# Second GEMM phase reordered: last two first-half column jobs interleaved per token tile, three-deep final buffers, output buffers and the last weight piece moved into freed activation slots

A Trainium2 kernel in raw Bass for eight cores, reviewed for correctness before it was run.

## The reference

~~~python
import numpy as np
import jax
import jax.numpy as jnp
def _softmax(x, axis=-1):
    return jax.nn.softmax(x, axis=axis)
def _gelu(x):
    return jax.nn.gelu(x, approximate=True)
def _silu(x):
    return jax.nn.silu(x)
def _sigmoid(x):
    return jax.nn.sigmoid(x)
def _layernorm(x, axis=-1, eps=1e-5):
    m = jnp.mean(x, axis=axis, keepdims=True)
    v = jnp.var(x, axis=axis, keepdims=True)
    return (x - m) / jnp.sqrt(v + eps)
def _scatter_add(tgt, idx, src, axis=0):
    return tgt.at[idx].add(src)
def _segment_sum(src, seg, n):
    return jax.ops.segment_sum(src, seg, n)
kernel_name = 'mk_sandwich_d1_jaxref_4096_87aedc'
def setup_inputs(seed: int = 0):
    np.random.seed(seed)
    _w = jnp.asarray
    def _L0_attn_setup():
        import jax, jax.numpy as jnp
        import numpy as np
        BLOCK_H = 32
        BLOCK_W = 32
        N_FEAT = 4096
        K_FEAT = 4096
        key = jax.random.key(seed)
        k1, k2, k3 = jax.random.split(key, 3)
        data = jax.random.normal(k1, (4, 1024, K_FEAT), dtype=jnp.float32)
        weight = jax.random.normal(k2, (N_FEAT, K_FEAT), dtype=jnp.float32) * 0.02
        nb, kb = (N_FEAT // BLOCK_H, K_FEAT // BLOCK_W)
        block_pattern = jax.random.randint(k3, (nb, kb), 0, 2, dtype=jnp.int32)
        mask = jnp.repeat(jnp.repeat(block_pattern, BLOCK_H, axis=0), BLOCK_W, axis=1)
        return {'data': data, 'weight': weight, 'mask': mask}
    _L0_attn_in = _L0_attn_setup()
    def _L0_ffn_setup():
        import jax, jax.numpy as jnp
        import numpy as np
        N_EXPERTS = 28
        TOP_K = 2
        RANK = 8
        LORA_ALPHA = 16
        SCALING = LORA_ALPHA / RANK
        TEMP = 1.0
        key = jax.random.key(seed)
        ks = jax.random.split(key, 5)
        B, S, D_IN, D_OUT = (4, 2048, 4096, 4096)
        x = jax.random.normal(ks[0], (B, S, D_IN), dtype=jnp.float32)
        base_W = jax.random.normal(ks[1], (D_OUT, D_IN), dtype=jnp.float32) * (1.0 / np.sqrt(D_IN))
        gate_W = jax.random.normal(ks[2], (N_EXPERTS, D_IN), dtype=jnp.float32) * (1.0 / np.sqrt(D_IN))
        lora_A = jax.random.normal(ks[3], (N_EXPERTS, RANK, D_IN), dtype=jnp.float32) * (1.0 / np.sqrt(D_IN))
        lora_B = jax.random.normal(ks[4], (N_EXPERTS, D_OUT, RANK), dtype=jnp.float32) * 0.01
        return {'x': x, 'base_W': base_W, 'gate_W': gate_W, 'lora_A': lora_A, 'lora_B': lora_B}
    _L0_ffn_in = _L0_ffn_setup()
    _d = {
        "L0_attn_data": _L0_attn_in["data"],
        "L0_attn_weight": _L0_attn_in["weight"],
        "L0_attn_mask": _L0_attn_in["mask"],
        "L0_ffn_base_W": _L0_ffn_in["base_W"],
        "L0_ffn_gate_W": _L0_ffn_in["gate_W"],
        "L0_ffn_lora_A": _L0_ffn_in["lora_A"],
        "L0_ffn_lora_B": _L0_ffn_in["lora_B"],
    }
    _x0 = _d["L0_attn_data"]
    _d["L0_attn_data"] = jax.random.normal(jax.random.fold_in(jax.random.key(seed), 1), (1, 16384, 4096), dtype=_x0.dtype)
    del _x0
    return _d
def reference(L0_attn_data, L0_attn_weight, L0_attn_mask, L0_ffn_base_W, L0_ffn_gate_W, L0_ffn_lora_A, L0_ffn_lora_B):
    def _L0_attn_ref(data, weight, mask):
        import jax, jax.numpy as jnp
        import numpy as np
        BLOCK_H = 32
        BLOCK_W = 32
        N_FEAT = 4096
        K_FEAT = 4096
        N, K = weight.shape
        nb, kb = (N // BLOCK_H, K // BLOCK_W)
        block_mask = mask.reshape(nb, BLOCK_H, kb, BLOCK_W).astype(jnp.float32).sum(axis=(1, 3)) > 0
        elem_mask = jnp.repeat(jnp.repeat(block_mask, BLOCK_H, axis=0), BLOCK_W, axis=1)
        w_masked = weight * elem_mask.astype(weight.dtype)
        out = jnp.einsum('bsk,nk->bsn', data, w_masked)
        return out
    def _L0_ffn_ref(x, base_W, gate_W, lora_A, lora_B):
        import jax, jax.numpy as jnp
        import numpy as np
        N_EXPERTS = 28
        TOP_K = 2
        RANK = 8
        LORA_ALPHA = 16
        SCALING = LORA_ALPHA / RANK
        TEMP = 1.0
        B, S, D_in = x.shape
        xf = x.reshape(B * S, D_in)
        base = xf @ base_W.T
        logits = xf @ gate_W.T
        top_vals, top_idx = jax.lax.top_k(logits, TOP_K)
        top_probs = jax.nn.softmax(top_vals / TEMP, axis=-1)
        N = xf.shape[0]
        gate_full = jnp.zeros((N, N_EXPERTS), dtype=xf.dtype).at[jnp.arange(N)[:, None], top_idx].add(top_probs)
        h = jnp.einsum('nd,erd->ner', xf, lora_A)
        h = h * (gate_full * SCALING)[:, :, None]
        lora_out = jnp.einsum('ner,eor->no', h, lora_B)
        out = base + lora_out
        return out.reshape(B, S, -1)
    x = L0_attn_data
    x = x + _layernorm(_L0_attn_ref(_layernorm(x, axis=-1), L0_attn_weight, L0_attn_mask), axis=-1)
    x = x + _layernorm(_L0_ffn_ref(_layernorm(x, axis=-1), L0_ffn_base_W, L0_ffn_gate_W, L0_ffn_lora_A, L0_ffn_lora_B), axis=-1)
    return x
~~~

## The kernel before

This version passed the check below.

Parts that the change does not touch are left out, as marked.

~~~python
import numpy as np
import ml_dtypes
import concourse.bass as bass
import concourse.mybir as mybir
from concourse.bass_utils import run_bass_kernel_spmd
F32 = mybir.dt.float32
BF16 = mybir.dt.bfloat16
I32 = mybir.dt.int32
AF = mybir.ActivationFunctionType
ALU = mybir.AluOpType
AX = mybir.AxisListType
NEG_BIG = -1e30
EPS = 1e-5
RSQRT_SEED = 1597463007.0
D = 4096
T = 2048
NT = 16
KC = 32
SW = 512
NW = 256
NE = 28
R = 8
ER = NE * R
AGW = ER + NE
SCALING = 2.0
SLOT = 16 * SW
G0 = list(range(0, 8))
G1 = list(range(8, 16))
ALL = G0 + G1
BANKS = 8
class Job:
    def __init__(self, n0, nw, col, pieces, tiles, sub=4):
        self.n0 = n0
        self.nw = nw
        self.col = col
        self.pieces = pieces
        self.tiles = tiles
        self.subs = [tiles[i:i + sub] for i in range(0, len(tiles), sub)]
def jobs():
    a, b, n = [], [], 0
    for j in range(2):
        a.append(Job(j * NW, NW, j, [(n, 0, 32)], ALL))
        n += 1
    for w, tiles in ((1, ALL), (2, ALL), (3, ALL), (4, G0), (5, G0), (6, G0),
                     (7, ALL), (6, G1), (5, G1), (4, G1)):
        a.append(Job(w * SW, SW, w + 1, [(n, 0, 16), (n + 1, 16, 32)], tiles))
        n += 2
    ag = [n]
    n += 1
    for w, tiles in ((0, G0), (1, G0), (2, G0), (3, ALL), (4, ALL), (5, ALL),
                     (6, ALL), (7, ALL), (2, G1), (1, G1), (0, G1)):
        if w == 3:
            ag.append(n)
            n += 1
        b.append(Job(w * SW, SW, w, [(n, 0, 16), (n + 1, 16, 32)], tiles,
                     sub=1 if (w, tiles) == (0, G1) else 4))
        n += 2
    return a, ag, b
JA, AG_ITEM, JB = jobs()
NCA = 9
NCB = 8
BACKLOG = 8
FINAL_BEHIND = {10: [8], 11: [9], 12: [10], 13: [11], 14: [12], 15: [13, 14, 15]}
BEHIND = {2: [0], 3: [1], 4: [2], 5: [3, 4], 6: [5], 7: [6, 7]}
def steps():
    yield "tp", None, [0]
    for t in range(NT):
        if t + 1 < NT:
            yield "tp", None, [t + 1]
        yield "a", JA[0], [t]
        if t > BACKLOG and t % 2:
            for e in range(4):
                yield "a", JA[1], [2 * (t - BACKLOG - 1) + e]
    for job in JA[2:8]:
        for sub in job.subs:
            yield "a", job, sub
    for sub in JA[8].subs[:2]:
        yield "a", JA[8], sub
    n = 0
    for job in JA[8:]:
        for sub in job.subs[-2:]:
            yield "a", job, sub
            for t in BEHIND.get(n, []):
                yield "th", None, [t]
            n += 1
    for t in G0:
        yield "h", 0, [t]
    n = 0
    for job in JB[:4]:
        for sub in job.subs[:2]:
            if job is JB[0]:
                yield "tg", None, sub
            yield "b", job, sub
            for t in BEHIND.get(n, []):
                yield "th", None, [t + 8]
            n += 1
    for t in G1:
        yield "h", 1, [t]
    for sub in JB[3].subs[2:]:
        yield "tg", None, sub
        yield "b", JB[3], sub
    for job in JB[4:]:
        for sub in job.subs:
            yield "b", job, sub
def narrow(job):
    return job.nw == NW
def direct(job):
    return job is JB[-1]
class Count:
    def __init__(self):
        self.unit_free = []
        self.out_of = {}
        self.store_of = {}
        self.sub_done = {}
        self.item_free = {}
        self.jobs_out = {}
        self.rows_done = {}
        ev = hu = m = first = st = 0
        for kind, job, tiles in steps():
            if kind in ("tp", "th"):
                for _ in range(4):
                    ev += 1
                    self.unit_free.append(("ev", ev))
                self.rows_done[kind, tiles[0]] = ev
            elif kind == "tg":
                ev += 1
                self.unit_free.append(("ev", ev))
                for t in tiles:
                    self.rows_done[kind, t] = ev
            elif kind == "h":
                hu += 1
                self.unit_free.append(("hu", hu))
                if tiles[0] in (G0[-1], G1[-1]):
                    self.item_free[AG_ITEM[job]] = ("hs", hu)
            else:
                for t in tiles:
                    ev += 1
                    m += 1
                    self.unit_free.append(("ev", ev))
                    self.out_of[kind, job.n0, t] = ev
                    if not narrow(job) or m % 2:
                        st += 1
                    if not direct(job):
                        self.store_of[kind, t] = st - 1
                    self.sub_done[kind, t] = ev
                if tiles[-1] == job.tiles[-1]:
                    if len(job.pieces) == 2:
                        first += 1
                        self.item_free[job.pieces[0][0]] = ("ra", first)
                    self.item_free[job.pieces[-1][0]] = ("mm", m)
                    self.jobs_out[kind, job.n0, tiles[-1]] = m
CNT = Count()
def host_layouts(W, mask, baseW, gateW, loraA, loraB):
    f = np.float32
    wp = W.reshape(8, SW, 128, 32).transpose(0, 2, 3, 1)
    wtn = np.stack([wp[0][:, :, j * NW:(j + 1) * NW] for j in range(2)])
    wtw = wp[1:].reshape(7, 128, 2, 16, SW).transpose(0, 2, 1, 3, 4)
    mk = mask.reshape(8, 16, 32, 128, 32).transpose(0, 3, 1, 2, 4)
    bw = baseW.reshape(8, SW, 2, 16, 128).transpose(0, 2, 4, 3, 1)
    agf = np.concatenate([loraA.reshape(ER, D).T, gateW.T], axis=1)
    ag = agf.reshape(KC, 128, AGW).transpose(1, 0, 2)
    lbf = np.zeros((256, D), dtype=f)
    lbf[:ER] = loraB.transpose(0, 2, 1).reshape(ER, D)
    lb = lbf.reshape(2, 128, 8, SW).transpose(2, 1, 0, 3)
    idm = np.asarray(np.eye(128).astype(ml_dtypes.bfloat16))
    c = np.ascontiguousarray
    return dict(wtn=c(wtn, dtype=f).reshape(2, 128, 32 * NW),
                wtw=c(wtw, dtype=f).reshape(7, 2, 128, 16 * SW),
                mk=c(mk, dtype=np.int32).reshape(8, 128, 16 * 1024),
                bw=c(bw, dtype=f).reshape(8, 2, 128, 16 * SW),
                ag=c(ag, dtype=f).reshape(128, KC * AGW),
                lb=c(lb, dtype=f).reshape(8, 128, 2 * SW),
                id=idm)
def build(nc, io):
# ... lines 175 to 177 left out
    stg = {"a": nc.dram_tensor("stga", [NT, 128, D], BF16).ap(),
           "b": nc.dram_tensor("stgb", [NT, 128, D], BF16).ap()}
    x1s = nc.dram_tensor("x1s", [NT, 128, D], BF16).ap()
    from contextlib import ExitStack
    st_ = ExitStack()
    sb = lambda name, shape, dt: st_.enter_context(nc.sbuf_tensor(name, shape, dt))
    sem = lambda name: st_.enter_context(nc.semaphore(name))
    pair = lambda n: [sem(n + "0"), sem(n + "1")]
    xT = sb("xT", [128, NT * D], BF16)
    ring = sb("ring", [128, 3 * SLOT], BF16)
    misc = sb("misc", [128, 12288], BF16)
    evs = sb("evs", [128, 2 * 1024], BF16)
    reg = sb("reg", [128, 4096], BF16)
    ident = sb("ident", [128, 128], BF16)
    acol = sb("acol", [128, NT * NCA], F32)
    qcol = sb("qcol", [128, NT * NCA], F32)
    bm = sb("bm", [128, 128], F32)
    msum = sb("msum", [128, 128], F32)
    bst = sb("bst", [128, 48], F32)
    sst = sb("sst", [128, 600], F32)
    ps = [st_.enter_context(nc.psum_tensor(f"ps{i}", [128, 512], F32))
          for i in range(BANKS)]
    off = {}
    cur = 0
    for name, n in (("mv", 4), ("v1", 4), ("hv", 4), ("t4", 4), ("mv0", 2 * NT),
                    ("nm0", NT), ("asum", 4), ("qsum", 4), ("mu", 4),
                    ("rA", NT), ("mrA", NT), ("r1", 2), ("fr", 1), ("rB", NT),
                    ("mrB", NT), ("lg", 4 * NE), ("m8", 32), ("i1", 8),
                    ("i2", 8), ("z1", NE), ("z2", NE), ("k1", 4 * NE),
                    ("k2", 4 * NE)):
# ... lines 208 to 214 left out
        return sst[:, off[name] + i:off[name] + i + n]
    def G(name, i=0, n=1):
        return gx[:, goff[name] + i:goff[name] + i + n]
    def slot(t):
        return xT[:, t * D:(t + 1) * D]
    def lhsT(t, k):
        return xT[:, t * D + k * 128:t * D + (k + 1) * 128]
    def slot3(t):
        return slot(t).rearrange("p (k z) -> p k z", k=KC, z=128)
    def wslot(item, n=SLOT):
        b = (item % 3) * SLOT
        return ring[:, b:b + n]
    XSET = [0, 1, 2] * 4 + [0, 1, 0, 0]
    def xprev(t):
        same = [e for e in range(t) if XSET[e] == XSET[t]]
        return same[-1] if same else None
    def xuse(t):
        return sum(XSET[e] == XSET[t] for e in range(t))
    LAST_IN_RING = max(t for t in range(NT) if XSET[t] == 1)
    def xf(t):
        return (misc[:, 0:8192], wslot(2), xT[:, 12 * D:14 * D])[XSET[t]].bitcast(F32)
    def xn(t):
        return (misc[:, 8192:12288], slot(15), slot(14))[XSET[t]]
    NXR = 5
    hfb = misc[:, 10240:12288]
    def xr(n):
        b = n % NXR
        return misc[:, b * 2048:(b + 1) * 2048].bitcast(F32)
    def mpiece(q):
        if q < 8:
            return xT[:, 8 * D + q * 2048:8 * D + (q + 1) * 2048]
        return reg[:, (q % 2) * 2048:(q % 2 + 1) * 2048]
    def hbt(g):
        return reg[:, 0:2048] if g == 0 else misc[:, 0:2048]
    def lbt(j):
        return reg[:, 2048 + (j % 2) * 1024:2048 + (j % 2 + 1) * 1024]
    def fz(t):
        return slot(2 * (t % 4))
    def fx(t):
        return slot(2 * (t % 4) + 1)
    def out_buffers():
        used, out = [0] * 4, []
        for n in range(2 * NT):
            b = n % 2 if n < NT else n % 4
            out.append((b, used[b]))
            used[b] += 1
        return out
    OUT = out_buffers()
    RING_FREE = (JB[-1].pieces[0][0] - 1) % 3
    def fo(n):
        b = OUT[n][0]
        if b < 2:
            z = misc[:, 2048 + 4096 * b:2048 + 4096 * (b + 1)]
        else:
            z = ring[:, RING_FREE * SLOT + 4096 * (b - 2):
                     RING_FREE * SLOT + 4096 * (b - 1)]
        return z.bitcast(F32)
    s_w = [sem(f"s_w{i}") for i in range(3)]
    s_m = pair("s_m"); s_lb = pair("s_lb")
    s_x = [sem(f"s_x{i}") for i in range(3)]
    s_me = [sem(f"s_me{i}") for i in range(8)]
    s_st = [sem(f"s_st{i}") for i in range(4)]; s_id = sem("s_id")
    s_y = [sem(f"s_y{i}") for i in range(2)]
    s_xr = [sem(f"s_xr{i}") for i in range(NXR)]
    s_x1w = pair("s_x1w"); c_tg = sem("c_tg")
    s_z = [sem(f"s_z{i}") for i in range(4)]
    s_fx = [sem(f"s_fx{i}") for i in range(4)]
    s_out = [sem(f"s_out{i}") for i in range(4)]
    c_fr = sem("c_fr"); c_fa = sem("c_fa")
    c_tp = sem("c_tp"); c_mm = sem("c_mm"); c_hs = sem("c_hs")
    c_ra = sem("c_ra"); c_ev = sem("c_ev"); c_hu = sem("c_hu")
    c_xn = sem("c_xn"); c_r0 = sem("c_r0"); c_mr = sem("c_mr")
    c_wm = sem("c_wm"); c_v = sem("c_v"); c_x1 = sem("c_x1")
    c_h = sem("c_h"); c_d = sem("c_d")
    c_e = sem("c_e"); c_y = sem("c_y")
    free_sem = {"ev": c_ev, "hu": c_hu, "hs": c_hs, "ra": c_ra, "mm": c_mm}
    def wait_bank(eng, u):
        if u >= BANKS:
            what, n = CNT.unit_free[u - BANKS]
            eng.wait_ge(free_sem[what], n)
    def wait_store(eng, d):
# ... lines 296 to 299 left out
    NPIECE = 64
    with nc.Block() as block:
        @block.gpsimd
        def _(g):
            def mask_of(q0, n):
                for q in range(q0, q0 + n):
                    if q >= 10:
                        g.wait_ge(c_mr, q - 1)
                    g.dma_start(mpiece(q), mk[q // 8][:, (q % 8) * 2048:
                                                      (q % 8 + 1) * 2048]
                                ).then_inc(s_me[q] if q < 8 else s_m[q % 2], 16)
            def weights(item, dst, src):
                if item >= 3:
                    what, n = CNT.item_free[item - 3]
                    g.wait_ge(free_sem[what], n)
                g.dma_start(dst, src).then_inc(s_w[item % 3], 16)
            def a_piece(job, h):
                item = job.pieces[h][0]
                if job.nw == NW:
                    src = wtn[job.n0 // NW]
                else:
                    src = wtw[job.n0 // SW - 1][h]
                weights(item, wslot(item), src)
            def b_job(j):
                job = JB[j]
                w = job.n0 // SW
                if j >= 2:
                    before = JB[j - 2]
                    g.wait_ge(c_mm, CNT.jobs_out["b", before.n0,
                                                 before.tiles[-1]])
                else:
                    g.wait_ge(c_mr, NPIECE)
                g.dma_start(lbt(j), lb[w]).then_inc(s_lb[j % 2], 16)
                for h in range(2):
                    item = job.pieces[h][0]
                    weights(item, wslot(item), bw[w][h])
            mask_of(0, 4)
            a_piece(JA[0], 0)
            mask_of(4, 4)
            a_piece(JA[1], 0)
            mask_of(8, 8)
            g.wait_ge(c_xn, LAST_IN_RING + 1)
            a_piece(JA[2], 0)
            made = 16
            for j in range(2, len(JA)):
                if made < NPIECE:
                    mask_of(made, 8)
                    made += 8
                a_piece(JA[j], 1)
                if j + 1 < len(JA):
                    a_piece(JA[j + 1], 0)
            weights(AG_ITEM[0], wslot(AG_ITEM[0], KC * AGW), ag)
            for j in range(3):
                b_job(j)
            weights(AG_ITEM[1], wslot(AG_ITEM[1], KC * AGW), ag)
            for j in range(3, len(JB)):
                b_job(j)
        @block.sync
        def _(sy):
            sy.dma_start(ident[:], id_ap).then_inc(s_id, 16)
            for t in range(NT):
                if xprev(t) is not None:
                    sy.wait_ge(c_xn, xprev(t) + 1)
                sy.dma_start(xf(t), xp_ap[t * 128:(t + 1) * 128, :]
                             ).then_inc(s_x[XSET[t]], 16)
            def load_y(t):
                wait_store(sy, CNT.store_of["a", t])
                sy.dma_start(slot(t), stg["a"][t]).then_inc(s_y[t % 2], 16)
            def load_xr(t, c):
                n = t * 4 + c
                if n >= NXR:
                    sy.wait_ge(c_x1, n - NXR + 1)
                sy.dma_start(xr(n), x_ap[t * 128:(t + 1) * 128,
                                         c * 1024:(c + 1) * 1024]
                             ).then_inc(s_xr[n % NXR], 16)
            def between(tiles):
# ... lines 376 to 380 left out
                for t in tiles:
# ... lines 382 to 384 left out
                    if t + 2 in tiles:
                        load_y(t + 2)
                    sy.wait_ge(c_x1, 4 * (t + 1))
                    sy.dma_start(x1s[t], slot(t)).then_inc(s_x1w[t % 2], 16)
            between(G0)
            between(G1)
            def load_final(t):
                if t == 0:
                    wait_store(sy, CNT.store_of["b", G0[-1]])
                wait_store(sy, CNT.store_of["b", t])
                if t >= 4:
                    sy.wait_ge(c_y, 2 * (t - 3))
                c = 0 if t < 8 else SW
                sy.dma_start(fz(t)[:, c:], stg["b"][t][:, c:]
                             ).then_inc(s_z[t % 4], 16)
                sy.dma_start(fx(t), x1s[t]).then_inc(s_fx[t % 4], 16)
            for t in range(4):
                load_final(t)
            for t in range(NT):
                for q in range(2):
                    n = 2 * t + q
                    sy.wait_ge(c_y, n + 1)
                    sy.dma_start(y_ap[t * 128:(t + 1) * 128,
                                      q * 2048:(q + 1) * 2048],
                                 fo(n)).then_inc(s_out[OUT[n][0]], 16)
                if t + 4 < NT:
                    load_final(t + 4)
            for n in range(2 * NT - 4, 2 * NT):
                b, uses = OUT[n]
                sy.wait_ge(s_out[b], 16 * (uses + 1))
        @block.tensor
        def _(pe):
            u = 0
            hs = 0
            seen = set()
            def bank(n):
                return ps[n % BANKS]
            def piece_ready(kind, item):
                if item in seen:
                    return
                seen.add(item)
                if kind == "a":
                    pe.wait_ge(c_wm, item + 1)
                else:
                    pe.wait_ge(s_w[item % 3], 16 * (item // 3 + 1))
            def token_ready(kind, t):
                if (kind, t) in seen:
                    return
                seen.add((kind, t))
                pe.wait_ge(c_ev, CNT.rows_done["tp" if kind == "a" else "th", t])
            def turn_gated(n, tiles):
                pe.wait_ge(c_hu, tiles[-1] + 1)
# ... lines 437 to 445 left out
                ins.then_inc(c_tg, 1)
            gated = None
            for kind, job, tiles in steps():
                if kind == "tg":
                    gated = (u, tiles)
                    u += 1
                elif kind in ("tp", "th"):
                    t = tiles[0]
                    if kind == "tp":
# ... lines 455 to 457 left out
                        rows = xn(t)
                    else:
                        pe.wait_ge(c_h, t + 1)
                        rows = slot(t)
                    for q in range(4):
                        wait_bank(pe, u)
# ... lines 464 to 470 left out
                elif kind == "h":
# ... lines 472 to 481 left out
                    u += 1
                else:
                    nw = job.nw
                    low = kind == "b"
                    j = JB.index(job) if low else 0
                    for h, (item, k0, k1) in enumerate(job.pieces):
                        last = h == len(job.pieces) - 1
                        piece_ready(kind, item)
                        w = wslot(item)
                        if last and gated:
                            turn_gated(*gated)
                            gated = None
                        for i, t in enumerate(tiles):
                            b = bank(u + i)
# ... lines 496 to 498 left out
                            for k in range(k0, k1):
                                ins = pe.matmul(
                                    b[:, 0:nw], lhsT(t, k),
                                    w[:, (k - k0) * nw:(k - k0 + 1) * nw],
                                    start=(k == 0),
                                    stop=(k == KC - 1 and not low))
                            if last and low:
                                wait_use(pe, s_lb, j)
                                if ("g", t) not in seen:
                                    seen.add(("g", t))
                                    pe.wait_ge(c_ev, CNT.rows_done["tg", t])
                                for c in range(2):
                                    z = c * 1024 + (t % 8) * 128
                                    ins = pe.matmul(
                                        b[:, 0:nw], hbt(t // 8)[:, z:z + 128],
                                        lbt(j)[:, c * SW:(c + 1) * SW],
                                        start=False, stop=(c == 1))
                            if last:
                                ins.then_inc(c_mm, 1)
                            elif tiles[-1] == job.tiles[-1] and t == tiles[-1]:
                                ins.then_inc(c_ra, 1)
                    u += len(tiles)
        @block.scalar
        def _(sc):
            u = 0
            tp = 0
            m = 0
            ev = 0
            def normalised(t):
                sc.wait_ge(c_r0, t + 1)
                if xprev(t) is not None:
                    sc.wait_ge(c_tp, 4 * (xprev(t) + 1))
                sc.activation(xn(t), xf(t), AF.Identity, bias=S("nm0", t)
                              ).then_inc(c_xn, 1)
            def final(t):
                sc.wait_ge(c_fr, t + 1)
                sc.wait_ge(s_z[t % 4], 16 * (t // 4 + 1))
                sc.wait_ge(c_ev, CNT.sub_done["b", t])
                for q in range(2):
                    n = 2 * t + q
                    b, uses = OUT[n]
                    if uses:
                        sc.wait_ge(s_out[b], 16 * uses)
                    sc.activation(fo(n), fz(t)[:, 2048 * q:2048 * (q + 1)],
                                  AF.Identity, bias=S("mrB", t),
                                  scale=S("rB", t)).then_inc(c_fa, 1)
            normalised(0)
            tg = 0
            d = 0
            for kind, job, tiles in steps():
                if kind == "tg":
                    tg += 1
                    sc.wait_ge(c_tg, tg)
                    z = (tiles[0] % 8) * 128
                    sc.activation(
                        hbt(tiles[0] // 8).rearrange("p (k z) -> p k z", k=2,
                                                     z=1024)[:, :, z:z + 512],
# ... lines 556 to 559 left out
                    u += 1
                elif kind in ("tp", "th"):
                    t = tiles[0]
                    if kind == "tp" and 8 <= t < 12:
                        sc.wait_ge(c_mr, 2 * (t - 7))
                    for q in range(4):
                        tp += 1
                        sc.wait_ge(c_tp, tp)
                        sc.activation(slot(t)[:, q * 1024:(q + 1) * 1024],
                                      ps[u % BANKS][:].bitcast(BF16), AF.Copy
                                      ).then_inc(c_ev, 1)
                        ev += 1
                        u += 1
                    if kind == "tp" and t + 1 < NT:
                        normalised(t + 1)
                elif kind == "h":
                    t = tiles[0]
                    if t % 4 == 3:
                        sc.wait_ge(c_d, t // 4 + 1)
                        sc.activation(G("e", 0, 4), G("d", 0, 4), AF.Exp
                                      ).then_inc(c_e, 1)
                    u += 1
                else:
                    for t in tiles:
                        col = t * NCA + job.col
                        half = m % 2 if narrow(job) else 0
                        m += 1
                        sc.wait_ge(c_mm, m)
                        p = ps[u % BANKS][:, 0:job.nw]
                        if direct(job):
                            sc.wait_ge(c_y, 2 * (t - 3))
                            out = fz(t)[:, job.n0:job.n0 + job.nw]
                        else:
                            if half == 0 and d >= 4:
                                sc.wait_ge(s_st[d % 4], 16 * (d // 4))
                            e0 = (d % 4) * SW + half * NW
                            out = evs[:, e0:e0 + job.nw]
                        sc.activation(out, p, AF.Copy,
                                      accum_out=acol[:, col:col + 1])
                        sc.activation(p, p, AF.Square,
                                      accum_out=qcol[:, col:col + 1]
                                      ).then_inc(c_ev, 1)
                        ev += 1
                        u += 1
                        if direct(job):
                            for f in FINAL_BEHIND.get(t, []):
                                final(f)
                            continue
                        if narrow(job) and half == 0:
                            first = t
                            continue
                        if narrow(job):
                            src = evs[:, e0 - NW:e0 + NW].rearrange(
                                "p (a n) -> p a n", a=2, n=NW)
                            dst = stg[kind][first:t + 1, :,
                                            job.n0:job.n0 + NW].transpose([1, 0, 2])
                        else:
                            src = evs[:, e0:e0 + SW]
                            dst = stg[kind][t][:, job.n0:job.n0 + SW]
                        sc.wait_ge(c_ev, ev)
                        sc.dma_start(dst, src).then_inc(s_st[d % 4], 16)
                        d += 1
        @block.vector
        def _(v):
# ... lines 624 to 629 left out
            def rsqrt(out, n):
                vw()
                vf(v.tensor_scalar(S("hv", 0, n), S("v1", 0, n), -0.5, None,
                                   ALU.mult))
                vf(v.tensor_scalar(out.bitcast(I32), S("v1", 0, n).bitcast(I32),
                                   -0.5, RSQRT_SEED, ALU.mult, ALU.add))
                for _ in range(3):
# ... lines 637 to 642 left out
                    vf(v.scalar_tensor_tensor(out, S("t4", 0, n), 1.5, out,
                                              ALU.add, ALU.mult))
            def mask_of(q0, n):
                for q in range(q0, q0 + n):
                    if q < 8:
                        v.wait_ge(s_me[q], 16)
                    else:
                        v.wait_ge(s_m[q % 2], 16 * (q // 2 - 3))
                    v.tensor_reduce(msum[:, 2 * q:2 * q + 2],
# ... lines 652 to 655 left out
                vf(v.tensor_scalar(bm[:, 2 * q0:2 * (q0 + n)],
                                   msum[:, 2 * q0:2 * (q0 + n)], 0.0, None,
                                   ALU.is_gt))
            def masked(job, h):
# ... lines 660 to 662 left out
                vw()
                v.wait_ge(s_w[item % 3], 16 * (item // 3 + 1))
                nb = job.nw // 32
                for b in range(nb):
# ... lines 667 to 670 left out
                ins.then_inc(c_wm, 1)
            def token_stats(t):
                v.wait_ge(s_x[XSET[t]], 16 * (xuse(t) + 1))
                for c in range(8):
                    vf(v.bn_stats(bst[:, 6 * c:6 * c + 6],
# ... lines 676 to 679 left out
                v.tensor_scalar(S("nm0", t), S("mv0", 2 * t), -1.0, None,
                                ALU.mult).then_inc(c_r0, 1)
            def out_stats(kind, tiles, nc_, rname, mname):
                v.wait_ge(c_ev, CNT.sub_done[kind, tiles[-1]])
                t0, n = tiles[0], len(tiles)
                def cols(a):
# ... lines 686 to 756 left out
            def gates(tiles):
# ... lines 758 to 783 left out
                v.wait_ge(c_e, tiles[0] // 4 + 1)
                vf(v.tensor_scalar(G("o", 0, 4), G("e", 0, 4), 1.0, None,
                                   ALU.add))
                vw()
# ... lines 788 to 792 left out
                vf(v.tensor_tensor(G("t", 0, 4), G("p1", 0, 4), G("p2", 0, 4),
                                   ALU.subtract))
                vf(v.tensor_scalar(G("c2", 0, 4), G("p2", 0, 4), SCALING, None,
                                   ALU.mult))
                vw()
                vf(v.tensor_scalar(G("c1", 0, 4), G("t", 0, 4), SCALING, None,
                                   ALU.mult))
                vw()
                for i, t in enumerate(tiles):
                    p = ps[hu[t] % BANKS]
                    vf(v.tensor_scalar(S("k2", i * NE, NE), S("k2", i * NE, NE),
                                       G("c2", i), None, ALU.mult))
                    vw()
                    vf(v.scalar_tensor_tensor(S("k1", i * NE, NE),
# ... lines 807 to 814 left out
                        hfb[:, z:z + ER].rearrange("p (e r) -> p e r", e=NE,
                                                   r=R),
                        p[:, 0:ER].rearrange("p (e r) -> p e r", e=NE, r=R),
                        S("k1", i * NE, NE).unsqueeze(2).to_broadcast(
                            [128, NE, R]),
                        ALU.mult).then_inc(c_hu, 1)
            def final(t):
                if t % 4 == 0:
                    out_stats("b", list(range(t, t + 4)), NCB, "rB", "mrB")
                v.wait_ge(s_fx[t % 4], 16 * (t // 4 + 1))
                for q in range(2):
                    n = 2 * t + q
                    b, uses = OUT[n]
                    if uses:
                        v.wait_ge(s_out[b], 16 * uses)
                    r = slice(2048 * q, 2048 * (q + 1))
                    vf(v.tensor_scalar(fo(n), fx(t)[:, r], S("mrB", t), None,
                                       ALU.add))
                    if q == 0:
                        v.wait_ge(s_z[t % 4], 16 * (t // 4 + 1))
                    vw()
                    v.scalar_tensor_tensor(fo(n), fz(t)[:, r], S("rB", t),
                                           fo(n), ALU.mult, ALU.add
                                           ).then_inc(c_y, 1)
            def last_stats(tiles):
                out_stats("b", tiles, NCB, "rB", "mrB")
                v.tensor_copy(S("fr"), S("rB", tiles[-1])).then_inc(
                    c_fr, tiles[-1] + 1 - (tiles[0] if tiles[0] > 8 else 0))
            def last(t):
                v.wait_ge(s_fx[t % 4], 16 * (t // 4 + 1))
                for q in range(2):
                    n = 2 * t + q
                    v.wait_ge(c_fa, n - 15)
                    v.tensor_tensor(fo(n), fo(n),
                                    fx(t)[:, 2048 * q:2048 * (q + 1)],
                                    ALU.add).then_inc(c_y, 1)
            vf(v.memset(S("i1", 0, 8), NEG_BIG))
            vf(v.memset(S("i2", 0, 8), NEG_BIG))
            token_stats(0)
            mask_of(0, 2)
            token_stats(1)
            mask_of(2, 2)
            token_stats(2)
            masked(JA[0], 0)
            token_stats(3)
            mask_of(4, 1)
            token_stats(4)
            mask_of(5, 1)
            token_stats(5)
            mask_of(6, 2)
            token_stats(6)
            masked(JA[1], 0)
            for t in range(7, 15):
                token_stats(t)
                mask_of(t + 1, 1)
            masked(JA[2], 0)
            token_stats(15)
            mask_of(16, 8)
            made = 24
            for j in range(2, 8):
                masked(JA[j], 1)
                masked(JA[j + 1], 0)
                if made < NPIECE:
                    mask_of(made, 8)
                    made += 8
            masked(JA[8], 1)
# ... lines 881 to 902 left out
            vf(v.memset(hfb, 0.0))
            gates(G0[0:4])
            gates(G0[4:8])
            for t in G1:
                between(t)
                if t > G1[0]:
                    rows(t - 1)
            rows(G1[-1])
            gates(G1[0:4])
            gates(G1[4:8])
            for t in G0:
                final(t)
            last_stats([8, 9])
            last(8)
            last_stats([10, 11])
            last(9)
            last(10)
            last_stats([12, 13])
            last(11)
            last_stats([14])
            last(12)
            last_stats([15])
            last(13)
            last(14)
            last(15)
    st_.close()
    return nc
def kernel(L0_attn_data, L0_attn_weight, L0_attn_mask, L0_ffn_base_W,
           L0_ffn_gate_W, L0_ffn_lora_A, L0_ffn_lora_B):
    n_cores = 8
    x = np.ascontiguousarray(
        np.asarray(L0_attn_data, dtype=np.float32).reshape(-1, D))
    xp = np.ascontiguousarray(
        x.reshape(-1, 128, 32).transpose(0, 2, 1)).reshape(-1, D)
# ... lines 937 to 946 left out
    io["x"] = nc.dram_tensor("x", [T, D], F32, kind="ExternalInput").ap()
    io["xp"] = nc.dram_tensor("xp", [T, D], F32, kind="ExternalInput").ap()
    io["y"] = nc.dram_tensor("y", [T, D], F32, kind="ExternalOutput").ap()
    for nm, dt_ in (("wtn", F32), ("wtw", F32), ("mk", I32), ("bw", F32),
                    ("ag", F32), ("lb", F32), ("id", BF16)):
        io[nm] = nc.dram_tensor(nm, list(host[nm].shape), dt_,
# ... lines 953 to 964 left out
~~~

## The change

The change shortens the kernel's tail. The last two column jobs for tiles 8 to 15 run tile by tile, so each tile's layernorm statistics and final output can follow directly behind its matmuls. All four weight pieces of these jobs must then be resident, so the last piece goes into activation slots 6 and 7, which are free once the first eight tiles are finished. The final z and x1 buffers shrink from four to three, and half of each late tile's output is staged in that tile's own activation slot. At the start, tile 15 moves to the ring input buffer and the mask reductions are regrouped behind the token statistics.

~~~diff
--- before.py
+++ after.py
@@ -46,23 +46,23 @@
         a.append(Job(w * SW, SW, w + 1, [(n, 0, 16), (n + 1, 16, 32)], tiles))
         n += 2
     ag = [n]
     n += 1
-    for w, tiles in ((0, G0), (1, G0), (2, G0), (3, ALL), (4, ALL), (5, ALL),
-                     (6, ALL), (7, ALL), (2, G1), (1, G1), (0, G1)):
-        if w == 3:
+    for w, tiles in ((0, G0), (1, G0), (2, G0), (3, G0), (4, G0), (5, ALL), (6, ALL),
+                     (7, ALL), (4, G1), (3, G1), (2, G1), (1, G1), (0, G1)):
+        if w == 5:
             ag.append(n)
             n += 1
         b.append(Job(w * SW, SW, w, [(n, 0, 16), (n + 1, 16, 32)], tiles,
-                     sub=1 if (w, tiles) == (0, G1) else 4))
+                     sub=1 if tiles is G1 and w < 2 else 4))
         n += 2
     return a, ag, b
 JA, AG_ITEM, JB = jobs()
 NCA = 9
 NCB = 8
 BACKLOG = 8
-FINAL_BEHIND = {10: [8], 11: [9], 12: [10], 13: [11], 14: [12], 15: [13, 14, 15]}
-BEHIND = {2: [0], 3: [1], 4: [2], 5: [3, 4], 6: [5], 7: [6, 7]}
+BEHIND = ({2: [0], 3: [1], 4: [2], 5: [3, 4], 6: [5], 7: [6, 7]},
+          {3: [8], 4: [9], 5: [10], 6: [11, 12], 7: [13], 8: [14], 9: [15]})
 def steps():
     yield "tp", None, [0]
     for t in range(NT):
         if t + 1 < NT:
@@ -79,34 +79,37 @@
     n = 0
     for job in JA[8:]:
         for sub in job.subs[-2:]:
             yield "a", job, sub
-            for t in BEHIND.get(n, []):
+            for t in BEHIND[0].get(n, []):
                 yield "th", None, [t]
             n += 1
     for t in G0:
         yield "h", 0, [t]
     n = 0
-    for job in JB[:4]:
+    for job in JB[:6]:
         for sub in job.subs[:2]:
             if job is JB[0]:
                 yield "tg", None, sub
             yield "b", job, sub
-            for t in BEHIND.get(n, []):
-                yield "th", None, [t + 8]
+            for t in BEHIND[1].get(n, []):
+                yield "th", None, [t]
             n += 1
     for t in G1:
         yield "h", 1, [t]
-    for sub in JB[3].subs[2:]:
+    for sub in JB[5].subs[2:]:
         yield "tg", None, sub
-        yield "b", JB[3], sub
-    for job in JB[4:]:
+        yield "b", JB[5], sub
+    for job in JB[6:-2]:
         for sub in job.subs:
             yield "b", job, sub
+    for t in G1:
+        for job in JB[-2:]:
+            yield "b", job, [t]
 def narrow(job):
     return job.nw == NW
 def direct(job):
-    return job is JB[-1]
+    return job in JB[-2:]
 class Count:
     def __init__(self):
         self.unit_free = []
         self.out_of = {}
@@ -114,8 +117,9 @@
         self.sub_done = {}
         self.item_free = {}
         self.jobs_out = {}
         self.rows_done = {}
+        self.mm_of = {}
         ev = hu = m = first = st = 0
         for kind, job, tiles in steps():
             if kind in ("tp", "th"):
                 for _ in range(4):
@@ -142,8 +146,9 @@
                         st += 1
                     if not direct(job):
                         self.store_of[kind, t] = st - 1
                     self.sub_done[kind, t] = ev
+                    self.mm_of[kind, job.n0, t] = m
                 if tiles[-1] == job.tiles[-1]:
                     if len(job.pieces) == 2:
                         first += 1
                         self.item_free[job.pieces[0][0]] = ("ra", first)
@@ -220,12 +225,15 @@
     def lhsT(t, k):
         return xT[:, t * D + k * 128:t * D + (k + 1) * 128]
     def slot3(t):
         return slot(t).rearrange("p (k z) -> p k z", k=KC, z=128)
+    LAST_ITEM = JB[-1].pieces[1][0]
     def wslot(item, n=SLOT):
+        if item == LAST_ITEM:
+            return xT[:, 6 * D:8 * D]
         b = (item % 3) * SLOT
         return ring[:, b:b + n]
-    XSET = [0, 1, 2] * 4 + [0, 1, 0, 0]
+    XSET = [0, 1, 2] * 4 + [0, 1, 0, 1]
     def xprev(t):
         same = [e for e in range(t) if XSET[e] == XSET[t]]
         return same[-1] if same else None
     def xuse(t):
@@ -248,27 +256,23 @@
         return reg[:, 0:2048] if g == 0 else misc[:, 0:2048]
     def lbt(j):
         return reg[:, 2048 + (j % 2) * 1024:2048 + (j % 2 + 1) * 1024]
     def fz(t):
-        return slot(2 * (t % 4))
+        return slot(2 * (t % 3))
     def fx(t):
-        return slot(2 * (t % 4) + 1)
+        return slot(2 * (t % 3) + 1)
     def out_buffers():
         used, out = [0] * 4, []
         for n in range(2 * NT):
-            b = n % 2 if n < NT else n % 4
+            t, q = n // 2, n % 2
+            b = q if t < 8 else 2 + t % 2 if q == 0 else t % 2
             out.append((b, used[b]))
             used[b] += 1
         return out
     OUT = out_buffers()
-    RING_FREE = (JB[-1].pieces[0][0] - 1) % 3
     def fo(n):
         b = OUT[n][0]
-        if b < 2:
-            z = misc[:, 2048 + 4096 * b:2048 + 4096 * (b + 1)]
-        else:
-            z = ring[:, RING_FREE * SLOT + 4096 * (b - 2):
-                     RING_FREE * SLOT + 4096 * (b - 1)]
+        z = misc[:, 2048 + 4096 * b:2048 + 4096 * (b + 1)] if b < 2 else slot(n // 2)
         return z.bitcast(F32)
     s_w = [sem(f"s_w{i}") for i in range(3)]
     s_m = pair("s_m"); s_lb = pair("s_lb")
     s_x = [sem(f"s_x{i}") for i in range(3)]
@@ -276,10 +280,10 @@
     s_st = [sem(f"s_st{i}") for i in range(4)]; s_id = sem("s_id")
     s_y = [sem(f"s_y{i}") for i in range(2)]
     s_xr = [sem(f"s_xr{i}") for i in range(NXR)]
     s_x1w = pair("s_x1w"); c_tg = sem("c_tg")
-    s_z = [sem(f"s_z{i}") for i in range(4)]
-    s_fx = [sem(f"s_fx{i}") for i in range(4)]
+    s_z = [sem(f"s_z{i}") for i in range(3)]
+    s_fx = [sem(f"s_fx{i}") for i in range(3)]
     s_out = [sem(f"s_out{i}") for i in range(4)]
     c_fr = sem("c_fr"); c_fa = sem("c_fa")
     c_tp = sem("c_tp"); c_mm = sem("c_mm"); c_hs = sem("c_hs")
     c_ra = sem("c_ra"); c_ev = sem("c_ev"); c_hu = sem("c_hu")
@@ -308,9 +312,11 @@
                     g.dma_start(mpiece(q), mk[q // 8][:, (q % 8) * 2048:
                                                       (q % 8 + 1) * 2048]
                                 ).then_inc(s_me[q] if q < 8 else s_m[q % 2], 16)
             def weights(item, dst, src):
-                if item >= 3:
+                if item == LAST_ITEM:
+                    g.wait_ge(c_mm, CNT.mm_of["b", JB[7].n0, G0[-1]])
+                elif item >= 3:
                     what, n = CNT.item_free[item - 3]
                     g.wait_ge(free_sem[what], n)
                 g.dma_start(dst, src).then_inc(s_w[item % 3], 16)
             def a_piece(job, h):
@@ -348,12 +354,12 @@
                 a_piece(JA[j], 1)
                 if j + 1 < len(JA):
                     a_piece(JA[j + 1], 0)
             weights(AG_ITEM[0], wslot(AG_ITEM[0], KC * AGW), ag)
-            for j in range(3):
+            for j in range(5):
                 b_job(j)
             weights(AG_ITEM[1], wslot(AG_ITEM[1], KC * AGW), ag)
-            for j in range(3, len(JB)):
+            for j in range(5, len(JB)):
                 b_job(j)
         @block.sync
         def _(sy):
             sy.dma_start(ident[:], id_ap).then_inc(s_id, 16)
@@ -391,25 +397,25 @@
             def load_final(t):
                 if t == 0:
                     wait_store(sy, CNT.store_of["b", G0[-1]])
                 wait_store(sy, CNT.store_of["b", t])
-                if t >= 4:
-                    sy.wait_ge(c_y, 2 * (t - 3))
-                c = 0 if t < 8 else SW
+                if t >= 3:
+                    sy.wait_ge(c_y, 2 * (t - 2))
+                c = 0 if t < 8 else 2 * SW
                 sy.dma_start(fz(t)[:, c:], stg["b"][t][:, c:]
-                             ).then_inc(s_z[t % 4], 16)
-                sy.dma_start(fx(t), x1s[t]).then_inc(s_fx[t % 4], 16)
-            for t in range(4):
+                             ).then_inc(s_z[t % 3], 16)
+                sy.dma_start(fx(t), x1s[t]).then_inc(s_fx[t % 3], 16)
+            for t in range(3):
                 load_final(t)
             for t in range(NT):
                 for q in range(2):
                     n = 2 * t + q
                     sy.wait_ge(c_y, n + 1)
                     sy.dma_start(y_ap[t * 128:(t + 1) * 128,
                                       q * 2048:(q + 1) * 2048],
                                  fo(n)).then_inc(s_out[OUT[n][0]], 16)
-                if t + 4 < NT:
-                    load_final(t + 4)
+                if t + 3 < NT:
+                    load_final(t + 3)
             for n in range(2 * NT - 4, 2 * NT):
                 b, uses = OUT[n]
                 sy.wait_ge(s_out[b], 16 * (uses + 1))
         @block.tensor
@@ -530,10 +536,10 @@
                     sc.wait_ge(c_tp, 4 * (xprev(t) + 1))
                 sc.activation(xn(t), xf(t), AF.Identity, bias=S("nm0", t)
                               ).then_inc(c_xn, 1)
             def final(t):
-                sc.wait_ge(c_fr, t + 1)
-                sc.wait_ge(s_z[t % 4], 16 * (t // 4 + 1))
+                sc.wait_ge(c_fr, t - 7)
+                sc.wait_ge(s_z[t % 3], 16 * (t // 3 + 1))
                 sc.wait_ge(c_ev, CNT.sub_done["b", t])
                 for q in range(2):
                     n = 2 * t + q
                     b, uses = OUT[n]
@@ -586,9 +592,9 @@
                         m += 1
                         sc.wait_ge(c_mm, m)
                         p = ps[u % BANKS][:, 0:job.nw]
                         if direct(job):
-                            sc.wait_ge(c_y, 2 * (t - 3))
+                            sc.wait_ge(c_y, 2 * (t - 2))
                             out = fz(t)[:, job.n0:job.n0 + job.nw]
                         else:
                             if half == 0 and d >= 4:
                                 sc.wait_ge(s_st[d % 4], 16 * (d // 4))
@@ -601,10 +607,12 @@
                                       ).then_inc(c_ev, 1)
                         ev += 1
                         u += 1
                         if direct(job):
-                            for f in FINAL_BEHIND.get(t, []):
-                                final(f)
+                            if job is JB[-2] and t > G1[0]:
+                                final(t - 1)
+                            if job is JB[-1] and t == G1[-1]:
+                                final(t)
                             continue
                         if narrow(job) and half == 0:
                             first = t
                             continue
@@ -820,9 +828,9 @@
                         ALU.mult).then_inc(c_hu, 1)
             def final(t):
                 if t % 4 == 0:
                     out_stats("b", list(range(t, t + 4)), NCB, "rB", "mrB")
-                v.wait_ge(s_fx[t % 4], 16 * (t // 4 + 1))
+                v.wait_ge(s_fx[t % 3], 16 * (t // 3 + 1))
                 for q in range(2):
                     n = 2 * t + q
                     b, uses = OUT[n]
                     if uses:
@@ -830,19 +838,18 @@
                     r = slice(2048 * q, 2048 * (q + 1))
                     vf(v.tensor_scalar(fo(n), fx(t)[:, r], S("mrB", t), None,
                                        ALU.add))
                     if q == 0:
-                        v.wait_ge(s_z[t % 4], 16 * (t // 4 + 1))
+                        v.wait_ge(s_z[t % 3], 16 * (t // 3 + 1))
                     vw()
                     v.scalar_tensor_tensor(fo(n), fz(t)[:, r], S("rB", t),
                                            fo(n), ALU.mult, ALU.add
                                            ).then_inc(c_y, 1)
-            def last_stats(tiles):
-                out_stats("b", tiles, NCB, "rB", "mrB")
-                v.tensor_copy(S("fr"), S("rB", tiles[-1])).then_inc(
-                    c_fr, tiles[-1] + 1 - (tiles[0] if tiles[0] > 8 else 0))
+            def last_stats(t):
+                out_stats("b", [t], NCB, "rB", "mrB")
+                v.tensor_copy(S("fr"), S("rB", t)).then_inc(c_fr, 1)
             def last(t):
-                v.wait_ge(s_fx[t % 4], 16 * (t // 4 + 1))
+                v.wait_ge(s_fx[t % 3], 16 * (t // 3 + 1))
                 for q in range(2):
                     n = 2 * t + q
                     v.wait_ge(c_fa, n - 15)
                     v.tensor_tensor(fo(n), fo(n),
@@ -863,13 +870,14 @@
             token_stats(5)
             mask_of(6, 2)
             token_stats(6)
             masked(JA[1], 0)
-            for t in range(7, 15):
+            for t in range(7, 12):
                 token_stats(t)
-                mask_of(t + 1, 1)
+            for t in range(12, NT):
+                token_stats(t)
+                mask_of(2 * t - 16, 2)
             masked(JA[2], 0)
-            token_stats(15)
             mask_of(16, 8)
             made = 24
             for j in range(2, 8):
                 masked(JA[j], 1)
@@ -911,21 +919,11 @@
             gates(G1[0:4])
             gates(G1[4:8])
             for t in G0:
                 final(t)
-            last_stats([8, 9])
-            last(8)
-            last_stats([10, 11])
-            last(9)
-            last(10)
-            last_stats([12, 13])
-            last(11)
-            last_stats([14])
-            last(12)
-            last_stats([15])
-            last(13)
-            last(14)
-            last(15)
+            for t in G1:
+                last_stats(t)
+                last(t)
     st_.close()
     return nc
 def kernel(L0_attn_data, L0_attn_weight, L0_attn_mask, L0_ffn_base_W,
            L0_ffn_gate_W, L0_ffn_lora_A, L0_ffn_lora_B):
~~~

## The check

The check is the build for the chip, then a run in the instruction-level simulator with its race detector on. The run must end, and the outputs must be finite and agree with the reference within bounds. The ways it can end:

A. it passes
B. a data race: two accesses to the same memory (SBUF, PSUM or DRAM) that nothing orders, a PSUM bank conflict among them
C. a semaphore race: a wait that different increments can meet, or an increment or clear that is not ordered with a wait and can change what the wait sees
D. deadlock or hang: instructions wait on each other for ever, whether the build finds the cycle, the simulator stops, or the run times out
E. NaN or inf turns up in an output or on the way
F. wrong values: finite, but they differ from the reference by more than the check allows
G. a read of memory that was never written or still holds another tile's data, or an access out of bounds
H. the build refuses the kernel: no space, an operand or instruction that the hardware rules do not allow, or a check of the builder such as low-precision accumulation
I. the chip stops the program with an error

## The review, before the run

**Item numbering.** JA uses items 0–21 and AG takes 22. JB[0..4] use 23–32, AG[1] is 33, and JB[5..12] use 34–49. The interleaved tail needs 46, 47 and 48 (ring slots 1, 2, 0) plus 49 in `xT[:, 6 * D:8 * D]`, which is 8192 columns and equals SLOT.

**Bytes of item 49: safe.** `g.wait_ge(c_mm, CNT.mm_of["b", JB[7].n0, G0[-1]])` follows the last matmul that reads slots 6 and 7. `fz`/`fx` now use slots 0–5 only.

**Semaphore of item 49: least trusted.** `weights` still ends in `.then_inc(s_w[item % 3], 16)`, and 46 % 3 = 49 % 3 = 1.
- Every other item i+3 is issued only after item i is free. The consumer must therefore already have passed its wait on item i, so one DMA at a time is outstanding per `s_w`.
- Item 49 drops that wait.
- Item 46 is issued after JB[9] ends (`item_free[43]`). Item 47 waits for `c_ra` of JB[10], and item 48 for `c_mm` at the end of JB[10]. Item 49 follows at once, because its own wait was met long before.
- The tensor engine first waits for item 46 in JB[11], tile 8, which comes after JB[10]'s last `c_mm`. No wait known to gpsimd proves that DMA 46 has landed.
- The tensor engine waits `s_w[1] >= 16*(46//3+1) = 256`. The fifteen earlier items give 240, and the last 16 can come from 46, from 49, or from a mix.
- The Trainium skill's DMA page warns of exactly this: two DMAs in flight on one semaphore can satisfy a wait before the first has fully landed, and sharing a queue gives no completion order.
- JB[10]'s matmuls probably give DMA 46 enough time in practice, but elapsed time is not an ordering. The visible code avoids this sharing elsewhere, with eight `s_me`, five `s_xr` and `s_out` waits before reuse.

**Other weights: safe.** AG[1] waits for JB[3]'s end, 34 and 35 for JB[4], and 36 for the `hs` count. `lbt(11)` and `lbt(12)` use different halves, each freed by JB[9] and JB[10].

**Final buffers: safe.** `load_final(t)` and the direct copy both wait for `c_y >= 2*(t-2)`, so tile t-3 is finished. `s_z` and `s_fx` targets of `16*(t//3+1)` match six loads on index 0 and five on each of the others. The direct jobs fill columns 0–1023 and the DMA fills 1024–4095. Each store sub has four tiles, so a tile's stores stay on one `s_st` chain and `wait_store` covers them.

**Output buffers: safe.** `slot(t)` for t ≥ 8 is written by ScalarE only after it evicted JB[12] tile t, so the tensor engine has finished reading it. Buffers 0 and 1 get 12 uses each, 2 and 3 get 4 each. Reuse waits on `s_out`, and the last four n values cover all four buffers.

**Tail liveness: safe.** `final(8)` runs after JB[11] tile 9 and needs `c_fr >= 1`, given by `last_stats(8)` after the G0 finals. JB[11] tile 11 needs `c_y >= 18`, which `last(8)` supplies after `final(8)`. `c_fa >= n-15` starts at n = 16. The sync engine can stall in `load_final(8)` only on JB[9] and JB[10] stores, which do not depend on VectorE's finals.

**Start phase: safe.** LAST_IN_RING becomes 15, so item 2 waits for `c_xn >= 16`. `xn(15)` is `slot(15)`; ScalarE first waits for tile 13's transposes (`c_tp >= 56`). The eviction in place goes quarter by quarter behind `c_tp`, as `th` already does. Masks 8–15 are reduced before `masked(JA[2], 0)`, and their loads wait only on earlier reductions.

**PSUM and numerics.** The unit list follows `steps()`, so the bank waits match. The arithmetic is unchanged and no new unwritten region is read.

Chances: A 25%, B 5%, C 62%, D 3%, E 1%, F 1%, G 1%, H 1%, I 1%.

Forecast: C

## The result

The version failed with a semaphore race.

~~~text
SemaphoreRace: Pool (I-287) increments semaphore 101:s_w1 from 256 to 272 and is not ordered after PE (I-11361)'s wait for it >= 256, which can be met by Pool (I-279) (incremented it to 256) and also by this update: on hardware the wait may pass after either.
~~~

## The repair

A later version passed the same check. Against the failing version:

~~~diff
--- before.py
+++ after.py
@@ -267,19 +267,19 @@
             b = q if t < 8 else 2 + t % 2 if q == 0 else t % 2
             out.append((b, used[b]))
             used[b] += 1
         return out
     OUT = out_buffers()
     def fo(n):
         b = OUT[n][0]
         z = misc[:, 2048 + 4096 * b:2048 + 4096 * (b + 1)] if b < 2 else slot(n // 2)
         return z.bitcast(F32)
-    s_w = [sem(f"s_w{i}") for i in range(3)]
+    s_w = [sem(f"s_w{i}") for i in range(3)]; s_wl = sem("s_wl")
     s_m = pair("s_m"); s_lb = pair("s_lb")
     s_x = [sem(f"s_x{i}") for i in range(3)]
     s_me = [sem(f"s_me{i}") for i in range(8)]
     s_st = [sem(f"s_st{i}") for i in range(4)]; s_id = sem("s_id")
     s_y = [sem(f"s_y{i}") for i in range(2)]
     s_xr = [sem(f"s_xr{i}") for i in range(NXR)]
     s_x1w = pair("s_x1w"); c_tg = sem("c_tg")
     s_z = [sem(f"s_z{i}") for i in range(3)]
     s_fx = [sem(f"s_fx{i}") for i in range(3)]
@@ -312,19 +312,20 @@
                     g.dma_start(mpiece(q), mk[q // 8][:, (q % 8) * 2048:
                                                       (q % 8 + 1) * 2048]
                                 ).then_inc(s_me[q] if q < 8 else s_m[q % 2], 16)
             def weights(item, dst, src):
                 if item == LAST_ITEM:
                     g.wait_ge(c_mm, CNT.mm_of["b", JB[7].n0, G0[-1]])
                 elif item >= 3:
                     what, n = CNT.item_free[item - 3]
                     g.wait_ge(free_sem[what], n)
-                g.dma_start(dst, src).then_inc(s_w[item % 3], 16)
+                g.dma_start(dst, src).then_inc(
+                    s_wl if item == LAST_ITEM else s_w[item % 3], 16)
             def a_piece(job, h):
                 item = job.pieces[h][0]
                 if job.nw == NW:
                     src = wtn[job.n0 // NW]
                 else:
                     src = wtw[job.n0 // SW - 1][h]
                 weights(item, wslot(item), src)
             def b_job(j):
                 job = JB[j]
@@ -425,18 +426,20 @@
             seen = set()
             def bank(n):
                 return ps[n % BANKS]
             def piece_ready(kind, item):
                 if item in seen:
                     return
                 seen.add(item)
                 if kind == "a":
                     pe.wait_ge(c_wm, item + 1)
+                elif item == LAST_ITEM:
+                    pe.wait_ge(s_wl, 16)
                 else:
                     pe.wait_ge(s_w[item % 3], 16 * (item // 3 + 1))
             def token_ready(kind, t):
                 if (kind, t) in seen:
                     return
                 seen.add((kind, t))
                 pe.wait_ge(c_ev, CNT.rows_done["tp" if kind == "a" else "th", t])
             def turn_gated(n, tiles):
                 pe.wait_ge(c_hu, tiles[-1] + 1)
~~~

## Which parts matter

Each of these was run through the same check:

- only the part of the repair at lines 276 to 276 (from `s_w = [sem(f"s_w{i}") for i in range(3)]`) of the failing version: failed with a semaphore race, as before
- the repair without its part at lines 321 to 321 (from `g.dma_start(dst, src).then_inc(s_w[item % 3], 16)`) of the failing version: failed with a semaphore race, as before
- the repair without its part at lines 434 to 434 (from `else:`) of the failing version: deadlocked ("DeadlockException: Deadlock detected! / simulate(): machine quiescent with 5 timeline(s) still parked — deadlock: /   core 0 I-11417: parked on SemWait { wait: SyncWait { sync_type: semaphore, id: 101, ant_name: Some("s_w1"), wait_mode: sem_ge_imm, wait_value: Some(272), wait_reg: None }, receive_overhead_ns: 12 }")

## Why

**The fault.** The change gives the last weight piece a buffer of its own but leaves it on a shared semaphore. `wslot` returns `xT[:, 6 * D:8 * D]` for `LAST_ITEM`. `weights` swaps the usual wait for `g.wait_ge(c_mm, CNT.mm_of["b", JB[7].n0, G0[-1]])`. The DMA still ends in `.then_inc(s_w[item % 3], 16)`.

**The arithmetic.** Items 0–21 belong to JA, 22 to the first AG load, 23–32 to JB[0..4], 33 to the second AG load, and 34–49 to JB[5..12]. `LAST_ITEM` is therefore 49, and 49 % 3 = 46 % 3 = 1. Items 1, 4, …, 46 are sixteen loads, so item 46 brings `s_w1` to 256. Item 49 brings it to 272. These are the values in the message: I-279 is item 46's load, I-287 is item 49's, and I-11361 is the tensor engine's wait for item 46.

**Why it was safe before.** Every item from 3 on waited for `CNT.item_free[item - 3]`. That count comes from the tensor engine's `c_ra`, `c_mm` or `c_hs`, raised by the last matmul that uses item - 3 or by one behind it. The reader had passed its wait on that item before the next increment of the same semaphore could be issued. The substitute wait protects the bytes of slots 6 and 7 but drops this second service.

**The order of events.**
- Pool issues item 46 after JB[9] has ended, and item 48 after the last `c_mm` of JB[10].
- The wait on JB[7] tile 7 was met long before, so item 49 follows directly behind item 48.
- The tensor engine first executes `pe.wait_ge(s_w[item % 3], 16 * (item // 3 + 1))` for item 46 in JB[11], behind JB[10]'s last matmul in program order.
- Nothing places that wait before item 49's increment. The sixteen counts above 240 can come from either DMA, or from both.

**The repair.** It adds `s_wl`, sends item 49's increment there, and makes the tensor engine wait `pe.wait_ge(s_wl, 16)` for it. `s_w1` then stops at 256 and only items 1, 4, …, 46 raise it, so `>= 256` means that item 46 has landed. `s_wl` has one increment and one wait. This cures the ambiguity and does not merely hide it.

**What the partial runs show.** The declaration alone leaves the same race. Without the change to the increment, `s_w1` still receives item 49's count and the race remains. Without the `elif`, nothing raises `s_w1` to the 272 that item 49's old wait asks for, since its increment went to `s_wl`. The tool shows that wait parked: `s_w1`, value 272. The new increment and the new wait are needed together, and both use the declared `s_wl`.

**A repair that would not serve.** Putting item 49 back behind `item_free[46]` should deadlock (not run). That count is raised at JB[11] tile 15. The interleaved order runs JB[12] tile 8 before it, and that tile needs item 49.

**What has nothing to do with it.** The repair leaves the three-deep `fz`/`fx`, the output buffers, the `XSET` change and the mask regrouping as they were, and the repaired version passes.

**Not settled.** No run shows the wait actually passing early or a wrong value coming of it. The message reports a missing order.

## On a chip

It could do harm: the Trainium skill's page "DMA: Bandwidth & Descriptors" says that two DMAs in flight on one semaphore can satisfy a wait before the first has fully landed, with stale data observed on trn2. Here the matmuls of JB[11] could read ring slot 1 still partly holding item 43's weights. Item 46 is issued a whole job earlier, so this would need a late DMA, and no run on a chip is shown.

## The review in hindsight

The review was right, and the forecast matches the message down to the number. The deciding step was to keep the buffer and the semaphore apart. It passed the bytes of item 49 as safe, then noticed that `weights` "still ends in `.then_inc(s_w[item % 3], 16)`" and that 46 and 49 share an index. It then stated what the replaced wait had been doing: the consumer "must therefore already have passed its wait on item i". Listing gpsimd's waits for items 46 to 49 against the tensor engine's first use of 46 showed that none came after that use. It also declined to accept JB[10]'s running time as an ordering. The parts it closed as safe are consistent with the repaired version passing unchanged in them.

## What to carry to other kernels

A wait that guards buffer reuse may also be what keeps increments of a shared semaphore one at a time. When a change moves a load to another buffer and gives it a different wait, check the semaphore separately: list every increment of it and show that each is issued only after the reader has passed the previous wait, or after a wait known to the issuer proves that the previous DMA has landed. If that cannot be shown, and the issuer has not waited for the earlier DMA either, one cure is to give the load its own semaphore and change both the increment and the wait. In the runs above, changing the increment without the wait deadlocked, and leaving the increment on the shared semaphore kept the race.
